# A change to a kernel

A Trainium2 kernel in Tile. Each change is traced through the code before it is run; then its result is given, and at the end why.

## The inputs

From the reference program:

~~~python
kernel_name = 'mk_adj_preln_d1_adj_256_f98fdc'
def setup_inputs(seed: int = 0):
    np.random.seed(seed)
    _w = jnp.asarray
    def _rec_inputs():
        import jax
        import jax.numpy as jnp
        _gk = jax.random.key(seed)
        x = -0.0005207 + 1.001 * jax.random.normal(jax.random.fold_in(_gk, 1), (3327, 256), jnp.float32)
        _a = jax.random.bernoulli(jax.random.fold_in(_gk, 2), 0.00120228, (3327, 3327))
        _a = jnp.logical_or(_a, jnp.eye(3327, dtype=bool))
        _af = _a.astype(jnp.float32)
        _af = _af * jax.random.uniform(jax.random.fold_in(_gk, 3), (3327, 3327), jnp.float32, 0.05, 1)
        adj = _af
        return x, adj
    x, adj = _rec_inputs()
    def _L0_gnn_setup():
        import jax, jax.numpy as jnp
        import numpy as np
        D_IN = 256
        D_ATTN = 64
        STEPS = 2
        TOP_P = 0.9
        TAU = 1.0
        LN_EPS = 1e-05
        N_NODES = 8192
        def _top_p_attention(X, W1, W2, W3):
            q = X @ W1.T @ W2.T
            k = X @ W3.T
            logits = q @ k.T / TAU
            probs = jax.nn.softmax(logits, axis=-1)
            idx = jnp.argsort(-probs, axis=-1)
            sp = jnp.take_along_axis(probs, idx, axis=-1)
            cs = jnp.cumsum(sp, axis=-1)
            keep_sorted = cs - sp < TOP_P
            rows = jnp.arange(probs.shape[0])[:, None]
            mask = jnp.zeros(probs.shape, dtype=bool).at[rows, idx].set(keep_sorted)
            A = probs * mask
            return A / jnp.maximum(A.sum(-1, keepdims=True), 1e-12)
        key = jax.random.key(seed)
        ks = jax.random.split(key, 8)
        N, d, da, steps = (N_NODES, D_IN, D_ATTN, STEPS)
        X = jax.random.normal(ks[0], (N, d), dtype=jnp.float32)
        S = jax.random.uniform(ks[1], (N, N), dtype=jnp.float32)
        W1 = jax.random.normal(ks[2], (da, d), dtype=jnp.float32) / np.sqrt(d)
        W2 = jax.random.normal(ks[3], (da, da), dtype=jnp.float32) / np.sqrt(da)
        W3 = jax.random.normal(ks[4], (da, d), dtype=jnp.float32) / np.sqrt(d)
        U1 = jax.random.normal(ks[5], (steps, d, d), dtype=jnp.float32) / np.sqrt(d)
        U2 = jax.random.normal(ks[6], (steps, d, d), dtype=jnp.float32) / np.sqrt(d)
        ln_g = jnp.ones((d,), dtype=jnp.float32)
        ln_b = jnp.zeros((d,), dtype=jnp.float32)
        return {'X': X, 'S': S, 'W1': W1, 'W2': W2, 'W3': W3, 'U1': U1, 'U2': U2, 'ln_g': ln_g, 'ln_b': ln_b}
    _L0_gnn_all = _L0_gnn_setup()
    _L0_gnn_in = {k: v for k, v in _L0_gnn_all.items() if k in ('W1', 'W2', 'W3', 'U1', 'U2', 'ln_g', 'ln_b', )}
    del _L0_gnn_all
    return {
        "x": x,
        "adj": adj,
        "L0_gnn_W1": _L0_gnn_in["W1"],
        "L0_gnn_W2": _L0_gnn_in["W2"],
        "L0_gnn_W3": _L0_gnn_in["W3"],
        "L0_gnn_U1": _L0_gnn_in["U1"],
        "L0_gnn_U2": _L0_gnn_in["U2"],
        "L0_gnn_ln_g": _L0_gnn_in["ln_g"],
        "L0_gnn_ln_b": _L0_gnn_in["ln_b"],
    }
~~~

## The kernel

This version passes the check below. Parts that the changes do not touch are left out, as marked.

~~~python
import math
from contextlib import ExitStack
import concourse.bass as bass
import concourse.tile as tile
from concourse import mybir
# ... lines 6 to 11 stand in the diff
AF = mybir.ActivationFunctionType
ALU = mybir.AluOpType
AX = mybir.AxisListType
PSUM = bass.MemoryType.PSUM
P = 128
N = 3327
D = 256
DA = 64
NT = (N + P - 1) // P
NP = NT * P
ND = D // P
# ... lines 23 to 27 left out
assert 0.1 * SCALE / N > 2.0 ** -15
@with_exitstack
def search_graph_layer(
# ... lines 31 to 35 left out
    w2t: bass.AP,
    w3t: bass.AP,
    u1t: bass.AP,
    u2t: bass.AP,
# ... lines 40 to 42 left out
):
    nc = tc.nc
    const = ctx.enter_context(tc.tile_pool(name="const", bufs=1))
    nodes = ctx.enter_context(tc.tile_pool(name="nodes", bufs=1))
    epool = ctx.enter_context(tc.tile_pool(name="e", bufs=4))
    scan = ctx.enter_context(tc.tile_pool(name="scan", bufs=1))
    adjp = ctx.enter_context(tc.tile_pool(name="adjp", bufs=2))
    tpool = ctx.enter_context(tc.tile_pool(name="tpool", bufs=2))
    row = ctx.enter_context(tc.tile_pool(name="row", bufs=2))
    small = ctx.enter_context(tc.tile_pool(name="small", bufs=4))
    ps_l = ctx.enter_context(tc.tile_pool(name="ps_l", bufs=2, space=PSUM))
    ps_t = ctx.enter_context(tc.tile_pool(name="ps_t", bufs=2, space=PSUM))
    ps_a = ctx.enter_context(tc.tile_pool(name="ps_a", bufs=1, space=PSUM))
    ps_r = ctx.enter_context(tc.tile_pool(name="ps_r", bufs=1, space=PSUM))
    ps_m = ctx.enter_context(tc.tile_pool(name="ps_m", bufs=2, space=PSUM))
# ... lines 58 to 67 left out
    ident = const.tile([P, P], F32, tag="ident", name="ident")
    make_identity(nc, ident)
    w1 = const.tile([P, ND, DA], F32, tag="w1", name="w1")
    w3 = const.tile([P, ND, DA], F32, tag="w3", name="w3")
    w2 = const.tile([DA, DA], F32, tag="w2", name="w2")
# ... lines 73 to 75 left out
    u1 = const.tile([P, 2, ND, D], F32, tag="u1", name="u1")
    u2 = const.tile([P, 2, ND, D], F32, tag="u2", name="u2")
# ... lines 78 to 97 left out
    def transposed(rows):
        pt = ps_t.tile([P, 4, P], F32, tag="pt", name="pt")
        for c in range(ND):
            nc.tensor.transpose(pt[:, c, :], rows[:, c * P : (c + 1) * P], ident)
        xT = row.tile([P, ND, P], F32, tag="xT", name="xT", bufs=4)
        nc.scalar.copy(xT, pt[:, :ND, :])
        return xT
    def weights(xa, t, z):
        xT = transposed(xa[:, t, :D])
        pq = ps_m.tile([P, D], F32, tag="pm", name="pq")
# ... lines 108 to 111 left out
        pq2 = ps_m.tile([P, D], F32, tag="pm", name="pq2")
        nc.tensor.matmul(pq2[:DA, :P], w2, q1, start=True, stop=True)
        qT = row.tile([DA, P], F32, tag="qT", name="qT")
        nc.scalar.copy(qT, pq2[:DA, :P])
        e = epool.tile([P, NP], F32, tag="e", name="e")
        for j in range(0, NP, 512):
            w = min(512, NP - j)
            pl = ps_l.tile([P, 512], F32, tag="pl", name="pl")
# ... lines 120 to 127 left out
    def nucleus(es, z):
# ... lines 129 to 135 left out
        low = small.tile([P, 2], I32, tag="low", name="low")
# ... lines 137 to 139 left out
        for k in range(BITS - 1, -1, -1):
            nc.vector.tensor_scalar(ncand, cand, -1.0, None, ALU.mult)
            for a in range(n):
                ja = scan.tile([P, NP], U8, tag="ja", name="ja")
                nc.scalar.activation(ja, es[a], AF.Relu, bias=ncand[:, a : a + 1],
                                     accum_out=over[:, a : a + 1])
                jv = scan.tile([P, NP], U8, tag="jv", name="jv")
                nc.vector.tensor_scalar(jv, es[a], cand[:, a : a + 1], None, ALU.is_ge, ALU.add,
                                        accum_out=cnt[:, a : a + 1])
# ... lines 149 to 158 left out
        for a in range(n):
            c = slice(a, a + 1)
            e = es[a]
            nc.vector.scalar_tensor_tensor(e, e, cand[:, c], e, ALU.is_ge, ALU.mult,
                                           accum_out=mass[:, c])
# ... lines 164 to 173 left out
    def attend(e, xa, dst):
        pa = ps_a.tile([P, D + 1], F32, tag="pa", name="pa")
        for j0 in range(0, NT, 4):
            w = min(4, NT - j0)
            pt = ps_t.tile([P, 4, P], F32, tag="pt", name="pt")
            for j in range(w):
                nc.tensor.transpose(pt[:, j, :], e[:, (j0 + j) * P : (j0 + j + 1) * P], ident)
            eT = tpool.tile([P, 4, P], F32, tag="eT", name="eT", bufs=3)
# ... lines 182 to 188 left out
    def diffuse(xf, t, w, dst):
        pr = ps_r.tile([P, D + 1], F32, tag="pr", name="pr")
        half = NT // 2
        for h in range(2):
            at = adjp.tile([P, half, P], F32, tag="at", name="at")
# ... lines 194 to 208 left out
    def finish(t, xf2, xa2):
# ... lines 210 to 215 left out
        pz = ps_m.tile([P, D], F32, tag="pm", name="pz")
        for i, (xT, u, n) in enumerate(parts):
# ... lines 218 to 222 left out
        xr = row.tile([P, D], F32, tag="xr", name="xr")
# ... lines 224 to 232 left out
    for step in range(2):
        xa = (x0, xa1)[step]
        xf = (x0, xf1)[step]
        for t in range(NT):
            xT = transposed(xa[:, t, :D])
            pk = ps_m.tile([P, D], F32, tag="pm", name="pk")
# ... lines 239 to 242 left out
        def start(g):
            z = small.tile([P, 2], F32, tag="z", name="z")
            return z, [weights(xa, t, z[:, i : i + 1]) for i, t in enumerate(groups[g])]
        ready = start(0)
        for g, ts in enumerate(groups):
# ... lines 248 to 251 left out
            for t in ts:
                if step == 0:
                    diffuse(xf, t, D + 1, xf1[:, t, :])
                else:
                    xf2s.append(row.tile([P, D], F32, tag="xf2", name="xf2"))
                    diffuse(xf, t, D, xf2s[-1])
            nucleus(es, z)
            for i, t in enumerate(ts):
                if step == 0:
                    attend(es[i], xa, xa1[:, t, :D])
                else:
                    xa2 = row.tile([P, D], F32, tag="xa2", name="xa2")
                    attend(es[i], xa, xa2)
# ... lines 265 to 269 left out
NSEG = -(-NP // SEG)
# ... lines 271 to 277 left out
HALF = NT // 2
# ... lines 279 to 281 left out
HALVES = 7
FIRST = 8 * P
CUT = 4
AD = 4
DIRECT = 4
LIST = 16
KT = DIRECT + 2
# ... lines 289 to 294 stand in the diff
    const = ctx.enter_context(tc.tile_pool(name="const", bufs=1))
    nodes = ctx.enter_context(tc.tile_pool(name="nodes", bufs=1))
    scan = ctx.enter_context(tc.tile_pool(name="scan", bufs=1))
    adjp = ctx.enter_context(tc.tile_pool(name="adjp", bufs=3))
    tpool = ctx.enter_context(tc.tile_pool(name="tpool", bufs=3))
    row = ctx.enter_context(tc.tile_pool(name="row", bufs=1))
    dram = ctx.enter_context(tc.tile_pool(name="dram", bufs=1, space=bass.MemoryType.DRAM))
    small = ctx.enter_context(tc.tile_pool(name="small", bufs=4))
    ps_l = ctx.enter_context(tc.tile_pool(name="ps_l", bufs=2, space=PSUM))
    ps_t = ctx.enter_context(tc.tile_pool(name="ps_t", bufs=2, space=PSUM))
    ps_a = ctx.enter_context(tc.tile_pool(name="ps_a", bufs=1, space=PSUM))
    ps_r = ctx.enter_context(tc.tile_pool(name="ps_r", bufs=1, space=PSUM))
    V, G, S, PE = nc.vector, nc.gpsimd, nc.scalar, nc.tensor
    rows_of = lambda t: min(P, N - t * P)
    valid = lambda t: 0 <= t < NT
# ... lines 310 to 321 stand in the diff
    for t0 in range(0, NT, 2):
        nc.sync.dma_start(
            x0[:, t0 : t0 + 2], x[t0 * P : (t0 + 2) * P].rearrange("(t p) d -> p t d", p=P)
# ... lines 325 to 347 stand in the diff
    for k, c in enumerate((-0.5, 0.5, -1.0, -0.5)):
        G.memset(half[:, k : k + 1], c)
    law = const.tile([P, 7, NT], F32, tag="law", name="law")
    one = const.tile([P, 8], F32, tag="one", name="one")
    for k, c in enumerate((1.0, -1.0, 5.0e-4, SQG[1], SQK[1], math.log(10.0), LNY, 1.0e-12)):
        G.memset(one[:, k : k + 1], c)
    of_s = const.tile([P, 4], F32, tag="of_s", name="of_s")
    for k, c in enumerate((SQG[0], SQG[2], -SQK[0], -SQK[2])):
        G.memset(of_s[:, k : k + 1], c)
    ones = const.tile([P, 1], F32, tag="ones", name="ones")
    G.memset(ones, 1.0)
    fl = const.tile([P, 1], F32, tag="fl", name="fl")
    G.memset(fl, 0.0)
    gsum = const.tile([DA, DA + 1], F32, tag="gsum", name="gsum")
    G.memset(gsum, 0.0)
    krs = const.tile([P, 2, DA + 1], F32, tag="krs", name="krs")
    G.memset(krs[:, :, DA : DA + 1], 1.0)
    upto = const.tile([P, P], F32, tag="upto", name="upto")
    G.memset(upto, 1.0)
    G.affine_select(upto, upto, pattern=[[1, P]], compare_op=ALU.is_gt, fill=0.0, base=0,
                    channel_multiplier=-1)
    place = const.tile([P, P], F32, tag="place", name="place")
    G.iota(place, pattern=[[1, P]], base=0, channel_multiplier=0, allow_small_or_imprecise_dtypes=True)
    part = const.tile([P, 1], F32, tag="part", name="part")
    G.iota(part, pattern=[[1, 1]], base=0, channel_multiplier=1, allow_small_or_imprecise_dtypes=True)
    back = const.tile([P, NT], F32, tag="back", name="back")
    G.iota(back, pattern=[[-1, NT]], base=NONE, channel_multiplier=-NT, allow_small_or_imprecise_dtypes=True)
    lists = const.tile([P, NT, LIST + 1], F32, tag="lists", name="lists")
    over = const.tile([P, NT], F32, tag="over", name="over")
    index = const.tile([P, NT, DIRECT + 1], I32, tag="index", name="index")
    ax = dram.tile([NT, P, D], F32, tag="ax", name="ax")
    bx = dram.tile([P, NT, D + 1], F32, tag="bx", name="bx")
# ... lines 380 to 390 stand in the diff
        V.bn_stats(st, rows)
        V.bn_aggr(mv, st)
        return mv
# ... lines 394 to 398 left out
    def transposed(rows, pt=None, xT=None):
        if pt is None:
            pt = ps_t.tile([P, 4, P], F32, tag="pt", name="pt")
        for c in range(ND):
            PE.transpose(pt[:, c, :], rows[:, c * P : (c + 1) * P], ident)
        if xT is None:
            xT = tpool.tile([P, ND, P], F32, tag="xT", name="xT", bufs=2)
# ... lines 406 to 456 stand in the diff
        ms = small.tile([P, 9], F32, tag="ms", name="ms")
        col = lambda k: ms[:, k : k + 1]
        V.scalar_tensor_tensor(mq[:, : DA + 1], mq[:, : DA + 1], 1.0, mq[:, DA + 1 :], ALU.mult, ALU.mult,
                               accum_out=col(1))
        minus = mq[:, 2 * DA + 1 :]
        G.tensor_tensor(col(2), col(1), half[:, 1:2], ALU.pow)
        G.tensor_scalar(ms[:, 3:7], of_s, col(2), 1.0e-4, ALU.mult, ALU.add)
# ... lines 464 to 470 stand in the diff
        for few in filter(len, few_of):
# ... lines 472 to 478 stand in the diff
            V.tensor_copy(law[:, 2, few[0] : few[-1] + 1 : 2], mq[:, : len(few), DA])
            for k, t in enumerate(few):
                V.scalar_tensor_tensor(mq[:, k, : DA + 1], mq[:, k, : DA + 1], 1.0, mq[:, k, DA + 1 :],
                                       ALU.mult, ALU.mult, accum_out=at(1, t, t + 1))
            yield
        a, b = ts[0], ts[-1] + 1
        s, var, m = (at(k, a, b) for k in range(3))
        S.activation(s, var, AF.Ln, bias=con(7))
        S.activation(s, s, AF.Exp, scale=0.5)
        for k, c in ((3, SQG[0]), (4, SQG[2]), (5, -SQK[0]), (6, -SQK[2])):
            G.tensor_scalar(at(k, a, b), s, c, 1.0e-4, ALU.mult, ALU.add)
        G.tensor_tensor(at(4, a, b), at(4, a, b), var, ALU.add)
        G.tensor_tensor(at(4, a, b), at(4, a, b), m, ALU.add)
        G.tensor_scalar(m, m, 0.25, LNY - 0.25 * math.log(0.1 / N), ALU.mult, ALU.add)
        G.tensor_scalar(var, var, 0.125, None, ALU.mult)
        G.tensor_tensor(var, var, m, ALU.add)
    def law_of(t):
# ... lines 496 to 527 stand in the diff
        S.activation(r["za"], r["za"], AF.Copy, accum_out=r["Z"])
        S.activation(col(0), r["Z"], AF.Ln)
        S.activation(col(2), col(0), AF.Relu, scale=-0.25, bias=ms(7))
        S.activation(col(2), col(2), AF.Exp, scale=-1.0, bias=con(6))
        S.activation(col(3), col(2), AF.Square, bias=con(3))
        S.activation(col(9), col(3), AF.Exp, scale=ms(3), bias=ms(8))
# ... lines 534 to 536 left out
    def through(e, f, guess, sign, total):
        ja = scan.tile([P, NP], U8, tag="ja", name="ja")
        S.activation(ja, e, f, bias=guess, scale=sign, accum_out=total)
    def measured_once(r):
        e, ms = r["e"], r["ms"]
        col = guessed(r, small.tile([P, 17], F32, tag="g", name="g"))
        S.activation(col(4), col(2), AF.Square, bias=con(4))
        S.activation(col(11), col(4), AF.Identity, scale=ms(5), bias=ms(6))
        S.activation(col(1), col(0), AF.Exp, scale=-1.0, bias=con(5))
        G.tensor_scalar(col(7), col(9), 0.5, None, ALU.mult)
        G.tensor_scalar(col(8), col(9), 0.5 * NP, None, ALU.mult)
# ... lines 548 to 557 left out
        S.activation(col(6), col(4), AF.Ln, scale=col(1), bias=con(2))
        S.activation(col(3), col(4), AF.Square, scale=col(1), bias=con(1))
        S.activation(col(3), col(3), AF.Ln, scale=0.5, bias=col(10))
        S.activation(col(3), col(3), AF.Identity, scale=-1.0, bias=col(6))
        S.activation(col(3), col(3), AF.Exp, scale=col(11))
        yield
        V.tensor_scalar(col(5), oa[:, 1:2], NP - 31.0, BIG, ALU.is_gt, ALU.mult)
# ... lines 565 to 568 left out
    def measured_twice(r):
        e, ms = r["e"], r["ms"]
        col = guessed(r, small.tile([P, 18], F32, tag="g", name="g"))
        S.activation(col(1), col(0), AF.Exp, scale=-1.0, bias=con(5))
        S.activation(col(11), col(2), AF.Square, bias=con(4))
# ... lines 574 to 584 left out
        S.activation(col(6), col(4), AF.Ln, scale=col(1), bias=con(2))
        S.activation(col(13), col(6), AF.Exp, scale=col(11), bias=col(7))
# ... lines 587 to 598 left out
        S.activation(col(2), d1, AF.Abs, scale=col(1), bias=con(1))
        S.activation(col(2), col(2), AF.Ln, scale=0.2, bias=col(10))
        S.activation(col(3), d1, AF.Ln, scale=col(1), bias=con(2))
# ... lines 602 to 609 left out
        S.activation(col(16), col(2), AF.Exp, scale=col(11), bias=col(6))
# ... lines 611 to 613 left out
    def settle(step, t, r):
        e, col, Z = r["e"], r["col"], r["Z"]
# ... lines 616 to 619 left out
        V.scalar_tensor_tensor(w, e, col(16), e, ALU.is_lt, ALU.mult, accum_out=d2)
# ... lines 621 to 627 left out
        at = lambda k: rec[:, step, k, t : t + 1]
# ... lines 629 to 655 left out
        V.tensor_reduce(at(2), cum[:, :n], AX.X, ALU.max)
    def prove(step):
# ... lines 658 to 667 left out
        n = N - (NT - 1) * P
# ... lines 669 to 678 left out
    class Sums:
        def __init__(self, step, live, xa, ahead):
            self.step, self.live, self.xa, self.ahead = step, live, xa, ahead
            self.turned, self.eT, self.out = 0, {}, {}
        def turn(self, g, made):
            while self.turned <= min(g + self.ahead, PARTS * (made + 1) - 1):
                t, k = divmod(self.turned, PARTS)
                e, j0 = self.live[self.step, t]["e"], 4 * k
                w = min(4, NT - j0)
                pt = ps_t.tile([P, 4, P], F32, tag="pt", name="pt")
                for j in range(w):
                    PE.transpose(pt[:, j, :], e[:, (j0 + j) * P : (j0 + j + 1) * P], ident)
                eT = tpool.tile([P, 4, P], F32, tag="eT", name="eT", bufs=3)
                S.copy(eT[:, :w, :], pt[:, :w, :])
                self.eT[self.turned] = eT
                self.turned += 1
        def sum(self, g):
            t, k = divmod(g, PARTS)
            if k == 0:
# ... lines 698 to 705 stand in the diff
                return t, (self.pa, self.live.pop((self.step, t))["ra"])
            n = rows_of(t)
            dst = row.tile([P, D], F32, tag="xa", name="xa", bufs=2)
            if n < P:
                V.memset(dst, 0.0)
            S.activation(dst[:n], self.pa[:n], AF.Copy, scale=self.live.pop((self.step, t))["ra"][:n])
            return t, dst
    def listed():
        pieces = [(t, j0, min(size, NT - j0)) for t in range(NT) for size in (HALF if t < HALVES else AD,)
                  for j0 in range(0, NT, size)]
        def asked(t, j0, n):
            at = (roomy[(2 * t + j0 // HALF) % 4] if t < HALVES else
                  adjp.tile([P, AD, P], F32, tag="at", name="at", bufs=2))
            nc.sync.dma_start(at[:, :n], adj[t, :, j0 : j0 + n, :])
            return at
        ahead = asked(*pieces[0])
        for k, (t, j0, n) in enumerate(pieces):
            at = ahead
# ... lines 724 to 727 left out
            V.tensor_reduce(fm[:, j0 : j0 + n], at[:, :n], AX.X, ALU.max, apply_absolute_value=True)
# ... lines 729 to 738 left out
            of = small.tile([P, LIST], F32, tag="of", name="of", bufs=2)
            V.tensor_scalar(of[:, DIRECT:], ls[:, DIRECT:LIST], 0.0, None, ALU.is_gt, ALU.add,
                            accum_out=over[:, t : t + 1])
            done.append(t)
            yield
    def packed(t):
        assert t in done
        ls, ov = lists[:, t, :], over[:, t : t + 1]
        pb = ps_t.tile([P, 4, P], F32, tag="pt", name="pb")
        PE.matmul(pb[:, 0, :1], upto, ov, start=True, stop=True)
        S.copy(ls[:, LIST:], pb[:, 0, :1])
        yield
        ohs[t] = oh = small.tile([P, P], F32, tag="oh", name="oh", bufs=2)
# ... lines 752 to 756 left out
        po = ps_t.tile([P, 4, P], F32, tag="pt", name="po")
# ... lines 758 to 763 left out
        of = small.tile([P, LIST], F32, tag="of", name="of", bufs=2)
        V.scalar_tensor_tensor(of[:, :n], place[:, :n], nth, lo, ALU.is_equal, ALU.mult, accum_out=nth)
        G.tensor_scalar(index[:, t, DIRECT:], nth, -1.0, float(NONE), ALU.mult, ALU.add)
    def adjacent(t):
        acs[t] = ac = adjp.tile([P, KT, P], F32, tag="ac", name="ac", bufs=2)
        rows = adj.rearrange("t p j r -> (t p j) r")
# ... lines 770 to 784 left out
    def fetched(table, t, w):
        xgs[t] = xg = adjp.tile([P, KT - 1, D + 1], F32, tag="xg", name="xg", bufs=2)
        rows = table.rearrange("p j d -> (p j) d")
# ... lines 788 to 791 left out
    def diffuse(ac, xg, own, w):
        pr = ps_r.tile([P, 2 * D], F32, tag="pr", name="pr")
        for k in range(KT):
            PE.matmul(pr[:, :w], ac[:, k, :], own if k == KT - 1 else xg[:, k, :w],
# ... lines 796 to 799 left out
    def first_end(t):
        aT = transposed(live.pop(("r", t)))
        yield
        pz = ps_r.tile([P, 2 * D], F32, tag="pr", name="pz")
        for c in range(ND):
            PE.matmul(pz, aT[:, c, :], u2[:, c].rearrange("p n d -> p (n d)"), start=c == 0, stop=c == ND - 1)
        S.copy(xw[:, t, :], pz[:, D:])
        sv = row.tile([P, D], F32, tag="sv", name="sv", bufs=2)
        S.copy(sv, pz[:, :D])
        G.tensor_tensor(sv, sv, x0[:, t, :], ALU.add)
        yield
        nc.sync.dma_start(sx[t], sv)
        yield from prep(aT, t)
    def finish(t, y, pa, ra):
        V.scalar_tensor_tensor(y, pa, ra, y, ALU.mult, ALU.add)
# ... lines 815 to 817 left out
        xr = row.tile([P, D], F32, tag="xr", name="xr", bufs=1)
        nc.sync.dma_start(xr, x[t * P : (t + 1) * P])
# ... lines 820 to 823 left out
        if t == NT - 1:
            G.tensor_tensor(xr, xr, bet, ALU.add)
            V.scalar_tensor_tensor(y, y, mv[:, 0:1], gam, ALU.subtract, ALU.mult)
            V.scalar_tensor_tensor(y, y, rstd, xr, ALU.mult, ALU.add)
        else:
            G.tensor_scalar(y, y, rstd, nm, ALU.mult, ALU.add)
            G.tensor_tensor(y, y, gam, ALU.mult)
            G.tensor_tensor(xr, xr, bet, ALU.add)
            G.tensor_tensor(y, y, xr, ALU.add)
        h = min(P, N - t * P)
        nc.sync.dma_start(out[t * P : t * P + h], y[:h])
    def proof():
        prove(1)
        yield
        pf = ps_t.tile([P, 4, P], F32, tag="pt", name="pf")
# ... lines 839 to 845 stand in the diff
            next(work, None)
    def returned(work):
        while True:
# ... lines 849 to 861 stand in the diff
                for c in range(ND):
                    PE.matmul(pzs[h], hT[:, 2 * s + h, c, :], u1[:, c].rearrange("p n d -> p (n d)"),
                              start=c == 0, stop=c == ND - 1)
            yield
            for h, pz in enumerate(pzs):
                t = 2 * s + h
                u = uh[:, t % 4, :] if t < NT - 4 else uk[:, t % 3, :]
# ... lines 869 to 874 stand in the diff
             for e in (wide, es[2]) for k in range(2)]
# ... lines 876 to 886 stand in the diff
            mv = small.tile([P, 2, 2], F32, tag="mv2", name="mv2", bufs=4)
            rn = small.tile([P, 2, 2], F32, tag="rn2", name="rn2", bufs=3)
# ... lines 889 to 896 left out
            scaled[q] = rn
        if 5 <= q < 15:
            run(lister, 1)
        if 0 <= q - 2 < HALF:
# ... lines 901 to 910 stand in the diff
            made[k] = pk
        if 0 <= q - 1 < HALF:
            k, rn = q - 1, scaled.pop(q - 1)
            pt = ps_t.tile([P, 4, P], F32, tag="pt", name="pt")
            for h in range(2):
                t = 2 * k + h
                S.activation(x0[:, t, :], x0[:, t, :], AF.Relu, bias=rn[:, 1, h : h + 1], scale=rn[:, 0, h : h + 1])
# ... lines 918 to 927 stand in the diff
            run(begun[0], 1)
        if q in (9, 12):
            run(begun[q // 3 - 2], 1)
# ... lines 931 to 948 stand in the diff
        own = row.tile([P, D + 1], F32, tag="own", name="own", bufs=2)
        nc.sync.dma_start(*((own[:, :D], vx[:, t, :]) if step else (own, bx[:, t, :])))
        s1 = row.tile([P, D], F32, tag="s1", name="s1", bufs=4)
        nc.sync.dma_start(s1, (sx if step else ax)[t])
        if step == 0:
            nc.sync.dma_start(cx[t], acs[t].rearrange("p k r -> p (k r)"))
        own_of[t] = own, s1
        yield
    def spread(step, t):
# ... lines 958 to 960 left out
        own, s1 = own_of.pop(t)
        a, w = acs.pop(t), D + 1 - step
        pr = yield from diffuse(a, xgs.pop(t), own[:, :w], w)
# ... lines 964 to 970 left out
        else:
            live["f", t] = s1
    def refetch(t):
        acs[t] = adjp.tile([P, KT, P], F32, tag="ac", name="ac", bufs=2)
        nc.sync.dma_start(acs[t].rearrange("p k r -> p (k r)"), cx[t])
        yield from fetched(vx, t, D)
# ... lines 977 to 996 left out
    for step in range(2):
        sums = Sums(step, live, xw if step else x0, AHEAD[step])
        for i in range(-1, NT + 2):
            if step == 0 and i == NT - 3:
                begun = [weights(1, t, live, False) for t in range(3)]
            if step == 1 and i == -1:
                ordered.append(len(trace))
            if step == 1 and i == -1:
                run(begun[0])
                prove(0)
                for e in es[4:]:
                    G.memset(e[:, N:NP], 0.0)
            work.update(
                n=work["m"],
                c=work["d"],
                d=settle(step, i, live[step, i]) if valid(i) else none,
                m=measured(step, live[step, i + 1]) if valid(i + 1) else none,
                s=spread(step, i - 2 + 2 * step) if valid(i - 2 + 2 * step) else none,
                w=later.pop((step, i + 2), none),
# ... lines 1016 to 1020 left out
                h=gathered(i) if step == 0 and valid(i) else none,
                b=none if step else product, q=none, v=proof() if step and i == NT else work.get("v", none),
# ... lines 1023 to 1033 stand in the diff
            if step == 0 and i == 0:
                work["w"] = begun[2]
            for k in range(PARTS):
# ... lines 1037 to 1040 left out
                for c in ({**OPEN, **LAST} if step else BEGIN).get(i, PLAN[step])[k]:
                    at = len(trace)
                    next(work[c], None)
                    if c == "g" and not step and len(trace) > at:
                        gate = next(n for n in reversed(trace[:at]) if n.engine == S.engine)
                        issue = next(n for n in trace[at:] if n.engine == G.engine)
# ... lines 1047 to 1049 left out
                for n in BLOCKS[step].get(k, (0,)) if summing else ():
                    ended = sums.sum(g + n)
                    if ended and step == 0:
                        live["r", ended[0]] = ended[1]
                    elif ended:
                        work["f"] = finish(ended[0], live.pop(("f", ended[0])), *ended[1])
            if step == 1 and i == -1:
                run(work["m"])
            if step == 0 and i == -1:
                G.memset(es[2][:, N:NP], 0.0)
            if step and i < 1:
                next(fetching)
            for c in ("lcnwqsepb" if i > -1 else "cnwqsepb") if step else "ocmwqseph" + "b" * (i > 0):
                run(work[c])
# ... lines 1064 to 1070 stand in the diff
        queue = [i for i in trace[since:until] if i.engine == engine]
        for one_, next_ in zip(queue, queue[1:]):
            tc.add_manual_dep(next_, one_.name, IN_ORDER, reason="order of the text")
# ... lines 1074 to 1081 left out
def kernel(x, adj, L0_gnn_W1, L0_gnn_W2, L0_gnn_W3, L0_gnn_U1, L0_gnn_U2, L0_gnn_ln_g, L0_gnn_ln_b):
    import numpy as np
    import concourse.bacc as bacc
    from concourse.bass_utils import run_bass_kernel_spmd
    xp = np.zeros((NP, D), np.float32)
    xp[:N] = np.asarray(x)
    ap = np.zeros((NP, NP), np.float32)
    ap[:N, :N] = np.asarray(adj)
    given = {
# ... lines 1091 to 1093 left out
        "w2t": np.asarray(L0_gnn_W2).T,
        "w3t": np.asarray(L0_gnn_W3).T,
        "u1t": np.asarray(L0_gnn_U1).transpose(0, 2, 1),
        "u2t": np.asarray(L0_gnn_U2).transpose(0, 2, 1),
# ... lines 1098 to 1106 left out
    args.append(nc.dram_tensor("out_0", (N, D), F32, kind="ExternalOutput").ap())
# ... lines 1108 to 1111 left out
~~~

## The check

Each version is built for the chip and then run in the instruction-level simulator with its race detector on. The run must end, and the outputs must be finite and agree with the reference within bounds. A version can fail by a data race, a semaphore race, a deadlock, NaN or inf, wrong values, a read of memory that it has not written, or a refusal by the build. The simulator fills memory that was never written with NaN and refuses most reads of bytes that still belong to an earlier tile. Tile gives a tile its slot at its first write; tiles of one tag take their slots in the order in which the code first writes them, while other ready work may be reordered; a deadlock over slots is found when the kernel is built.

## Change 1, to the kernel above

~~~diff
--- before.py
+++ after.py
@@ -6,6 +6,7 @@
 from concourse.masks import make_identity
 from concourse._compat import with_exitstack
 F32 = mybir.dt.float32
+F32R = mybir.dt.float32r
 I32 = mybir.dt.int32
 I16 = mybir.dt.int16
 U8 = mybir.dt.uint8
@@ -289,6 +290,7 @@
 BEHIND = mybir.DependencyInfo(mybir.DependencyClass.Sync, mybir.DependencyReason.DATA)
 IN_ORDER = mybir.DependencyInfo(mybir.DependencyClass.NoSync, mybir.DependencyReason.DATA)
 NONE = NP - 1
+SPOOLED = NT - 4
 @with_exitstack
 def guess_graph_layer(ctx, tc, x, adj, w1t, w2t, w3t, u1t, u2t, ln_g, ln_b, out, flag):
     nc = tc.nc
@@ -310,12 +312,11 @@
     S.preload_act_table_set("natural_log_exp_and_others")
     x0 = nodes.tile([P, NT, D], F32, tag="x0", name="x0")
     xw = nodes.tile([P, NT, D], F32, tag="xw", name="xw")
-    both = nodes.tile([P, 2, HALF, P], F32, tag="both", name="both")
-    after = nodes.tile([P, HALF, P], F32, tag="after", name="after")
+    keys = nodes.tile([P, NP], F32R, tag="keys", name="keys")
+    asks = nodes.tile([P, HALF, P], F32, tag="asks", name="asks")
     low, high = slice(0, DA), slice(DA, P)
-    keys_of = lambda step, a: after[(low, high)[a]] if step else both[(low, high)[a], a]
     query_at = lambda t: (high, low)[t % 2]
-    query_of = lambda t: both[query_at(t), t % 2, t // 2, :]
+    query_of = lambda t: asks[query_at(t), t // 2, :]
     es = [nodes.tile([P, NP], F32, tag=f"e{k}", name=f"e{k}") for k in range(4)]
     es += [x0.rearrange("p t d -> p (t d)")[:, k * NP : (k + 1) * NP] for k in range(2)]
     rrs = nodes.tile([P, NT], F32, tag="rrs", name="rrs")
@@ -325,23 +326,31 @@
         )
     ident = const.tile([P, P], F32, tag="ident", name="ident")
     make_identity(nc, ident)
-    wk = const.tile([P, ND, 3 * DA], F32, tag="wk", name="wk")
+    wk = const.tile([P, ND, P], F32, tag="wk", name="wk")
     w1r = w1t.rearrange("(c p) a -> p c a", p=P)
     w3r = w3t.rearrange("(c p) a -> p c a", p=P)
-    for k, src in enumerate((w3r, w1r, w3r)):
-        nc.scalar.dma_start(wk[:, :, k * DA : (k + 1) * DA], src)
-    w2d = const.tile([P, P], F32, tag="w2d", name="w2d")
-    for h in range(2):
-        for c in range(2):
-            nc.sync.dma_start(w2d[h * DA : (h + 1) * DA, c * DA : (c + 1) * DA], w2t)
+    wl = row.tile([P, ND, P], F32, tag="sv", name="wl", bufs=2)
+    w2 = row.tile([DA, DA], F32, tag="xr", name="w2", bufs=1)
+    nc.scalar.dma_start(wl[:, :, :DA], w1r)
+    nc.scalar.dma_start(wl[:, :, DA:], w3r)
+    nc.scalar.dma_start(w2, w2t)
+    nc.scalar.dma_start(wk[:, :, :DA], w3r)
+    pw = ps_t.tile([P, 4, P], F32, tag="pt", name="pw")
+    for c in range(ND):
+        PE.transpose(pw[:, c, :], wl[:, c, :], ident)
+    w1 = row.tile([DA, ND, P], F32, tag="xa", name="w1", bufs=2)
+    S.copy(w1, pw[:DA, :ND, :])
+    pw = ps_t.tile([P, 4, P], F32, tag="pt", name="pw")
+    for c in range(ND):
+        PE.matmul(pw[:, c, :DA], w1[:, c, :], w2, start=True, stop=True)
+    S.copy(wk[:, :, DA:], pw[:, :ND, :DA])
     u1 = const.tile([P, ND, 2, D], F32, tag="u1", name="u1")
-    u2 = const.tile([P, ND, 2, D], F32, tag="u2", name="u2")
+    u2 = u1
     gam = const.tile([P, D], F32, tag="gam", name="gam")
     bet = const.tile([P, D], F32, tag="bet", name="bet")
     uh = es[3][:, : 4 * (2 * D + 1)].rearrange("p (n d) -> p n d", n=4)
-    uk = after.rearrange("p j r -> p (j r)")[:, : 3 * (2 * D + 1)].rearrange("p (n d) -> p n d", n=3)
-    for u in (uh, uk):
-        G.memset(u[:, :, 2 * D :], 1.0)
+    uk = xw[:, 6:13].rearrange("p t d -> p (t d)")[:, : 3 * (2 * D + 1)].rearrange("p (n d) -> p n d", n=3)
+    G.memset(uh[:, :, 2 * D :], 1.0)
     for e in (es[0], es[1], es[3]):
         G.memset(e[:, N:NP], 0.0)
     half = const.tile([P, 4], F32, tag="half", name="half")
@@ -380,11 +389,15 @@
     vx = dram.tile([P, NT, D], F32, tag="vx", name="vx")
     sx = dram.tile([NT, P, D], F32, tag="sx", name="sx")
     cx = dram.tile([NT, P, KT * P], F32, tag="cx", name="cx")
-    qm = const.tile([P, 2, 2 * DA + 2], F32, tag="qm", name="qm")
+    kx = dram.tile([P, NP], F32, tag="kx", name="kx")
+    qm = const.tile([P, 2, 2, 2 * DA + 2], F32, tag="qm", name="qm")
+    G.memset(qm, 0.0)
+    for step in range(2):
+        for h, rows in enumerate((high, low)):
+            G.tensor_copy(qm[rows, step, h, :DA], ident[rows, rows])
     rec = const.tile([P, 2, 4, NT], F32, tag="rec", name="rec")
     bb = const.tile([P, TOPK + 1], F32, tag="bb", name="bb")
     G.memset(bb[:, 0:1], 0.0)
-    w2x = const.tile([P, P], F32, tag="w2x", name="w2x")
     def spread_of(rows):
         st = small.tile([P, 6], F32, tag="bn", name="st")
         mv = small.tile([P, 2], F32, tag="mv", name="mv")
@@ -406,51 +419,47 @@
         S.copy(xT, pt[:, :ND, :])
         return xT
     def prep(xT, t):
-        j, h = divmod(t, 2)
         pk = ps_t.tile([P, 4, P], F32, tag="pt", name="pk")
         for c in range(ND):
-            PE.matmul(pk[:, 0, :], wk[:, c, h * DA : h * DA + P], xT[:, c, :], start=c == 0, stop=c == ND - 1)
+            PE.matmul(pk[:, 0, :], wk[:, c, :], xT[:, c, :], start=c == 0, stop=c == ND - 1)
         if t in COUNTED:
             for c in range(ND):
                 PE.matmul(pk[:, 1, :DA], xT[:, c, :], wk[:, c, :DA], start=c == 0, stop=c == ND - 1)
-        kp = (low, high)[h]
         kr = krs[:, t // 2 % 2, :]
         if t in COUNTED:
             S.copy(kr[:, :DA], pk[:, 1, :DA])
-        S.copy(after[kp, j, :], pk[kp, 0, :])
-        S.copy(query_of(t), pk[query_at(t), 0, :])
+        kq = tpool.tile([P, P], F32, tag="kq", name="kq", bufs=2)
+        kt = keys[:, t * P : (t + 1) * P] if t >= SPOOLED else tpool.tile([P, P], F32R, tag="kt", name="kt", bufs=2)
+        S.copy(kt[low], pk[low, 0, :])
+        S.copy(kq, pk[:, 0, :])
+        yield
+        V.tensor_tensor(kt[high], kq[low], kt[low].bitcast(F32), ALU.subtract)
+        nc.sync.dma_start(query_of(t), kq[high])
+        if t < SPOOLED:
+            nc.sync.dma_start(kx[:, t * P : (t + 1) * P], kt.bitcast(F32))
         if t not in COUNTED:
             return
-        yield
         pg = ps_t.tile([P, 4, P], F32, tag="pt", name="pg")
         PE.matmul(pg[:DA, 0, : DA + 1], kr[:, :DA], kr, start=True, stop=True)
         gt = small.tile([DA, DA + 1], F32, tag="gt", name="gt", bufs=2)
         S.copy(gt, pg[:DA, 0, : DA + 1])
         G.tensor_tensor(gsum, gsum, gt, ALU.add)
     def moments(step, gram):
-        gs = small.tile([DA, DA + 1], F32, tag="gs", name="gs", bufs=1)
         n = sum(rows_of(t) for t in COUNTED)
-        V.tensor_scalar(gs, gram, 1.0 / n, None, ALU.mult)
+        at = qm[low, step, 1, DA:]
+        V.tensor_scalar(at[:, 1 : DA + 1], gram[:, :DA], 1.0 / n, None, ALU.mult)
+        V.tensor_scalar(at[:, 0:1], gram[:, DA : DA + 1], 1.0 / n, None, ALU.mult)
+        V.tensor_scalar(at[:, DA + 1 :], gram[:, DA : DA + 1], -1.0 / n, None, ALU.mult)
+        V.tensor_copy(qm[high, step, 0, DA:], at)
+    def fetch(step, t):
+        q2 = tpool.tile([P, P], F32, tag="q2", name="q2", bufs=2)
+        for rows in (low, high):
+            nc.sync.dma_start(q2[rows], query_of(t))
+        fetched_q[step, t] = q2
+    def project(step, t):
         pq = ps_t.tile([P, 4, P], F32, tag="pt", name="pq")
-        PE.matmul(pq[:, 0, : DA + 1], w2x[:DA, :], gs, start=True, stop=True)
-        V.tensor_copy(qm[:, step, :DA], w2d[:, :DA])
-        V.tensor_copy(qm[:, step, DA : DA + 1], pq[:, 0, DA : DA + 1])
-        V.tensor_copy(qm[:, step, DA + 1 : 2 * DA + 1], pq[:, 0, :DA])
-        V.tensor_scalar(qm[:, step, 2 * DA + 1 :], pq[:, 0, DA : DA + 1], -1.0, None, ALU.mult)
-    def project(step, t, queries=True, law=True):
-        qp = query_at(t)
-        pq = ps_t.tile([P, 4, P], F32, tag="pt", name="pq")
-        pm = pq[:, 1:3, :].rearrange("p a b -> p (a b)")[:, : 2 * DA + 2]
-        qT = ms = None
-        if queries:
-            PE.matmul(pq[:, 0, :], w2d[qp, :], query_of(t), start=True, stop=True)
-        if law:
-            PE.matmul(pm, query_of(t), qm[qp, step, :], start=True, stop=True)
-        if queries:
-            qT = tpool.tile([P, P], F32, tag="qT", name="qT", bufs=3)
-            S.copy(qT, pq[:, 0, :])
-        if not law:
-            return qT, ms
+        pm = pq[:, :2, :].rearrange("p a b -> p (a b)")[:, : 2 * DA + 2]
+        PE.matmul(pm, asks[:, t // 2, :], qm[:, step, t % 2, :], start=True, stop=True)
         mq = small.tile([P, 2 * DA + 2], F32, tag="mq", name="mq", bufs=2)
         S.copy(mq, pm)
         yield
@@ -464,7 +473,7 @@
         G.tensor_scalar(col(7), col(1), 0.5, minus, ALU.mult, ALU.subtract)
         G.tensor_scalar(col(7), col(7), 0.25, LNY - 0.25 * math.log(0.1 / N), ALU.mult, ALU.add)
         G.tensor_scalar(col(8), col(1), minus, col(4), ALU.subtract, ALU.add)
-        return qT, col
+        return col
     def laws(ts):
         at = lambda k, a, b: law[:, k, a:b]
         few_of = [ts[h::2][n : n + 3] for n in range(0, len(ts), 3) for h in range(2)]
@@ -472,7 +481,7 @@
             pq = ps_t.tile([P, 4, P], F32, tag="pt", name="pq")
             pm = pq.rearrange("p a b -> p (a b)")[:, : 3 * (2 * DA + 2)].rearrange("p (t n) -> p t n", t=3)
             for k, t in enumerate(few):
-                PE.matmul(pm[:, k, :], query_of(t), qm[query_at(t), 1, :], start=True, stop=True)
+                PE.matmul(pm[:, k, :], asks[:, t // 2, :], qm[:, 1, t % 2, :], start=True, stop=True)
             wide = scan.tile([P, NP], F32, tag="w", name="wide")
             mq = wide[:, : 3 * (2 * DA + 2)].rearrange("p (t n) -> p t n", t=3)
             V.tensor_copy(mq[:, : len(few)], pm[:, : len(few)])
@@ -496,32 +505,31 @@
         return lambda k: law[:, {7: 1, 8: 4}.get(k, k), t : t + 1]
     def weights(step, t, live, known=True):
         r = dict(Z=rec[:, step, 3, t : t + 1])
-        qT, r["ms"] = yield from project(step, t, law=known and not step)
+        r["ms"] = None
+        if known and not step:
+            r["ms"] = yield from project(step, t)
         if known and step:
             r["ms"] = law_of(t)
+        q2 = fetched_q.pop((step, t))
+        qT = tpool.tile([P, 2, P], F32R, tag="qT", name="qT", bufs=2)
+        V.tensor_copy(qT[:, 0, :], q2)
+        V.tensor_tensor(qT[:, 1, :], q2, qT[:, 0, :].bitcast(F32), ALU.subtract)
         yield
         r["ms"] = r["ms"] or early.get(t)
         r["e"] = e = es[(2, 3, 0, 1, 4, 5)[t % 6] if step else t % 4]
-        r["za"] = za = small.tile([P, CUT + 1], F32, tag="za", name="za")
+        r["za"] = za = small.tile([P, CUT], F32, tag="za", name="za")
         live[step, t] = r
-        w = HALF * P
-        wd = w // CUT
+        wd = NP // CUT
         for n in range(CUT):
             c = n * wd
-            pl = ps_l.tile([P, 2, 512], F32, tag="pl", name="pl")
-            for a in range(2):
-                p = slice(a * DA, (a + 1) * DA)
-                PE.matmul(pl[:, a, :wd], qT[p, :],
-                          keys_of(step, a).rearrange("p a b -> p (a b)")[:, c : c + wd],
-                          start=True, stop=True)
+            pl = ps_l.tile([P, 2 * 512], F32, tag="pl", name="pl")
+            for a, b in ((0, 512), (512, wd)):
+                for k in range(2):
+                    PE.matmul(pl[:, a:b], qT[:, k, :], keys[:, c + a : c + b], start=k == 0, stop=k == 1)
+            w = min(wd, N - c)
+            S.activation(e[:, c : c + w], pl[:, :w], AF.Exp, accum_out=za[:, n : n + 1])
             if n < CUT - 1:
-                S.activation(e.rearrange("p (a n) -> p a n", a=2)[:, :, c : c + wd], pl[:, :, :wd],
-                             AF.Exp, accum_out=za[:, n : n + 1])
                 yield
-            else:
-                S.activation(e.rearrange("p (a n) -> p a n", a=2)[:, :, c : w - 1], pl[:, :, : wd - 1],
-                             AF.Exp, accum_out=za[:, n : n + 1])
-                S.activation(e[:, w - 1 : w], pl[:, 0, wd - 1 : wd], AF.Exp, accum_out=za[:, n + 1 :])
     def guessed(r, g):
         r["col"] = col = lambda k: g[:, k : k + 1]
         ms = r["ms"]
@@ -698,8 +706,7 @@
                 self.pa = ps_a.tile([P, 2 * D], F32, tag="pa", name="pa")[:, :D]
             eT = self.eT.pop(g)
             for c in range(4 * k, min(4 * k + 4, NT)):
-                j = c % HALF * 2 + c // HALF
-                PE.matmul(self.pa, eT[:, c - 4 * k, :], self.xa[:, j, :], start=c == 0, stop=c == NT - 1)
+                PE.matmul(self.pa, eT[:, c - 4 * k, :], self.xa[:, c, :], start=c == 0, stop=c == NT - 1)
             if k < PARTS - 1:
                 return None
             if self.step:
@@ -839,7 +846,7 @@
         PE.matmul(pf[:1, 0, :1], fl, ones, start=True, stop=True)
         V.tensor_copy(flag, pf[:1, 0, :1])
     own_of = {}
-    live, ohs, acs, xgs, done, early = {}, {}, {}, {}, [], {}
+    live, ohs, acs, xgs, done, early, fetched_q = {}, {}, {}, {}, [], {}, {}
     none = iter(())
     def run(work, n=99):
         for _ in range(n):
@@ -849,13 +856,15 @@
             try:
                 next(work)
             except StopIteration as end:
-                return end.value[1]
+                return end.value
     hT = xw.rearrange("p t (c r) -> p t c r", r=P)
     def products():
         for s in range(HALF):
             if s % 2 or s == HALF - 1:
-                pl = ps_l.tile([P, 2, 512], F32, tag="pl", name="pz")
-                pzs = [pl[:, h, :] for h in range(2)]
+                pl = ps_l.tile([P, 2 * 512], F32, tag="pl", name="pz")
+                pzs = [pl[:, h * 512 : (h + 1) * 512] for h in range(2)]
+                if s == HALF - 2:
+                    G.memset(uk[:, :, 2 * D :], 1.0)
             else:
                 pzs = [ps_r.tile([P, 2 * D], F32, tag="pr", name="pz"), ps_a.tile([P, 2 * D], F32, tag="pa", name="pz")]
             for h in range(2):
@@ -869,6 +878,9 @@
                 (V.tensor_copy if s < 4 or s % 2 else S.copy)(u[:, : 2 * D], pz)
                 nc.sync.dma_start(ax[t], u[:, :D])
                 nc.sync.dma_start(bx[:, t, :], u[:, D:])
+            if s == HALF - 1:
+                for n in range(2):
+                    nc.sync.dma_start(u2[:, :, n], u2t[n].rearrange("(c p) e -> p c e", p=P))
             yield
     wide = scan.tile([P, NP], F32, tag="w", name="wide")
     roomy = [e[:, k * HALF * P : (k + 1) * HALF * P].rearrange("p (j r) -> p j r", r=P)
@@ -876,11 +888,13 @@
     lister, product = listed(), products()
     begun = [weights(0, t, live, False) for t in range(3)]
     pgram = ps_a.tile([P, 2 * D], F32, tag="pa", name="pgram")
-    scaled, turned, made = {}, {}, {}
+    scaled, turned, made, raw = {}, {}, {}, {}
     for q in range(HALF + 5):
         if 0 <= q - 3 < HALF:
             k, pk = q - 3, made.pop(q - 3)
-            V.tensor_copy(both[:, :, k, :], pk[:, :2, :])
+            raw[k] = kq = tpool.tile([P, 2, P], F32, tag="kq", name="kq", bufs=2)
+            S.copy(keys[low, 2 * k * P : (2 * k + 2) * P], pk[low, :2, :].rearrange("p t r -> p (t r)"))
+            V.tensor_copy(kq, pk[:, :2, :])
             if 2 * k in COUNTED:
                 V.tensor_copy(krs[:, k % 2, :DA], pk[:, 2, :DA])
         if q < HALF:
@@ -901,10 +915,8 @@
             k, pt = q - 2, turned.pop(q - 2)
             S.copy(hT[:, 2 * k : 2 * k + 2].rearrange("p t c r -> p (t c) r"), pt)
             pk = ps_t.tile([P, 4, P], F32, tag="pt", name="pk")
-            for h in range(2):
-                for c in range(ND):
-                    PE.matmul(pk[:, h, :], wk[:, c, h * DA : h * DA + P], hT[:, 2 * k + h, c, :],
-                              start=c == 0, stop=c == ND - 1)
+            for c in range(ND):
+                PE.matmul(pk[:, :2, :], wk[:, c, :], hT[:, 2 * k : 2 * k + 2, c, :], start=c == 0, stop=c == ND - 1)
             if 2 * k in COUNTED:
                 for c in range(ND):
                     PE.matmul(pk[:, 2, :DA], hT[:, 2 * k, c, :], wk[:, c, :DA], start=c == 0, stop=c == ND - 1)
@@ -918,10 +930,18 @@
                 for c in range(ND):
                     PE.transpose(pt[:, 2 * h + c, :], x0[:, t, c * P : (c + 1) * P], ident)
             turned[k] = pt
+        if 0 <= q - 4 < HALF:
+            k, kq = q - 4, raw.pop(q - 4)
+            at = keys[:, 2 * k * P : (2 * k + 2) * P]
+            V.tensor_tensor(at[high], kq[low].rearrange("p t r -> p (t r)"), at[low].bitcast(F32), ALU.subtract)
+            for h in range(2):
+                nc.sync.dma_start(query_of(2 * k + h), kq[high, h, :])
         if 0 <= q - 4 < HALF and 2 * (q - 4) in COUNTED:
             k = q - 4
             kr = krs[:, k % 2, :]
             PE.matmul(pgram[:DA, : DA + 1], kr[:, :DA], kr, start=2 * k == COUNTED[0], stop=2 * k == COUNTED[-1])
+        if q in (5, 8, 11):
+            fetch(0, q // 3 - 1)
         if q == 6:
             run(begun[0], 1)
         if q in (8, 11, 14):
@@ -931,18 +951,12 @@
         if q == 5:
             for n in range(2):
                 nc.sync.dma_start(u1[:, :, n], u1t[n].rearrange("(c p) e -> p c e", p=P))
-        if q == 10:
-            pw = ps_t.tile([P, 4, P], F32, tag="pt", name="pw")
-            PE.transpose(pw[:, 0, :], w2d, ident)
-            S.copy(w2x, pw[:, 0, :])
     moments(0, pgram[:DA, : DA + 1])
     for k in range(3):
-        early[k] = returned(project(0, k, queries=False))
+        early[k] = returned(project(0, k))
     live[0, 0]["ms"] = early[0]
     run(begun[0])
     run(packed(0))
-    for n in range(2):
-        nc.sync.dma_start(u2[:, :, n], u2t[n].rearrange("(c p) e -> p c e", p=P))
     nc.sync.dma_start(gam, ln_g.to_broadcast([P, D]))
     nc.sync.dma_start(bet, ln_b.to_broadcast([P, D]))
     def asked_for(step, t):
@@ -1023,11 +1037,16 @@
                 l=laws(range(3, NT)) if step and i == -1 else work["l"] if step and i == 0 else none,
             )
             if i >= 0 and valid(i + 3):
+                fetch(step, i + 3)
                 later[step, i + 3] = weights(step, i + 3, live)
                 work["q"] = itertools.islice(later[step, i + 3], 2 - step)
             if step == 0 and i >= NT - 2 and i < NT + 1:
                 work["w"] = itertools.islice(begun[i - NT + 2], CUT - 1)
+            if step == 0 and i == NT - 2:
+                for a, b in ((0, 7), (7, 13), (13, SPOOLED)):
+                    nc.sync.dma_start(keys[:, a * P : b * P].bitcast(F32), kx[:, a * P : b * P])
             if step == 0 and i >= NT - 3 and i < NT:
+                fetch(1, i - NT + 3)
                 work["q"] = itertools.islice(begun[i - NT + 3], 1)
             if i == -1:
                 work["w"] = begun[1] if step == 0 else itertools.chain(begun[1], begun[2])
@@ -1064,7 +1083,7 @@
             if step == 0 and i == NT:
                 moments(1, gsum)
                 for t in range(3):
-                    live[1, t]["ms"] = returned(project(1, t, queries=False))
+                    live[1, t]["ms"] = returned(project(1, t))
     run(work["f"])
     for engine, since, until in ((PE.engine, begin, None), (S.engine, begin, None), (V.engine, begin, None),
                                  (G.engine, begin, None), (nc.sync.engine, begin, ordered[0])):
~~~

### Trace

1. Hunks in order.
 a. Adds `F32R` and `SPOOLED = NT - 4` (22).
 b. `both` and `after` give way to `keys` [P,3328] F32R and `asks` [P,13,128]; `query_of` points into `asks`.
 c. `wk` shrinks to 128 columns and is built from `wl`, `w2`, `w1` (row tags sv, xr, xa) through two `pt` tiles. `w2d` goes, `u2 = u1`, and `uk` moves into `xw`.
 d. DRAM `kx` is added; `qm` becomes [P,2,2,130] and is zeroed; `w2x` goes.
 e. `prep` writes tiles `kq`, `kt`, `keys`, `asks`, `kx`.
 f. `moments`, `project` and `laws` are reworked, and `fetch` fills `q2` (bufs=2).
 g. `weights`: `qT` becomes [P,2,P] F32R, `bufs=2` (was 3); `pl` keeps two banks; `za` becomes [P,4].
 h. `sum` indexes `c` directly.
 i. `returned`, `products`, and the prologue's `raw` stage with `fetch(0, ...)`.
 j. Main loop: `fetch`, and reload of `keys` from `kx` at i == 24.

2. Constants. NT = 26, HALF = 13, NP = 3328. In bytes per partition, `both` + `after` = 13312 + 6656 and `keys` + `asks` = 13312 + 6656. The rest: wk -512, u2 -4096, w2d and w2x -1024, qm +1040, kq +2048, kt +1024, q2 +1024, qT from 1536 to 2048 (+512), gs -260. The net is slightly negative, so no space fault arises here.

3. Is the combined weight right? `PE.transpose(pw[:, c, :], wl[:, c, :], ident)` puts W1's chunk on partitions 0..63, and `w1[:, c, :]` against `w2` gives W1ᵀ·W2ᵀ for that chunk. Both halves of `wl` are loaded first. Each of the two `start=True` matmuls is a complete sum in its own columns. The Trainium skill's PSUM page says that flag clears the bits of the bank, not the data, so the first result stays. Sound.

4. Does the zero half of `qm` meet NaN in `asks`? `G.memset(qm, 0.0)` comes first. Even t uses high rows with h = 0, odd t uses low with h = 1, matching `query_at`. `project(0, k)` follows the whole prologue, where all 26 queries are sent, so both halves of `asks[:, t // 2, :]` are finite. Columns DA.. hold mean, Gram matrix and minus mean, the old order. Closed by the memset and by that order.

5. Is the split product right? `keys` low holds the rounded key and high its residue; `q2` holds the query in both halves; `qT` holds the rounded query and its residue. The sum over 128 rows and k = 0, 1 gives all four partial products. The `tensor_tensor` inputs are both in low, with output in high, so no two inputs start in different quadrants. Pieces are 0:512 and 512:832, one bank each, with separate starts. The last activation covers 831 columns and leaves the zero at column 3327. `za` gets all four columns. Sums now pair column block c with row block c, which fits the new natural order.

6. Are prologue keys ready? The high part of pair k is made at q = k + 4. The first chunk needs tiles 0..6, pairs 0..3, made by q = 7 and used from q = 8. The second needs pair 6 (q = 10), used at 11; the third needs pair 9 (q = 13), used at 14. `fetch(0, 0)` at q = 5 reads queries sent at q = 4. Closed.

7. Is the `q2` ring of two sufficient? Main loop: `fetch(step, i + 3)` and the reading `work["q"]` share an iteration. Prologue: fetched at 5, 8, 11; read at 6, 9, 12. By itself it holds, if the `V.tensor_copy(qT...)` that reads it can run.

8. Is the `qT` ring of two sufficient? In steady state tile i+3 is made by "q" in iteration i and read by "w" in i+1, while "q" makes the next: two live. The three early generators need a separate count.
 With `known=False` a generator runs thus: next 1 writes `qT`; nexts 2, 3, 4 issue chunks 0, 1, 2; next 5 issues chunk 3, which still reads `qT[:, k, :]`.

9. Prologue: `begun[0]` writes its `qT` at q = 6, `begun[1]` at 9, `begun[2]` at 12. Chunk 3 of `begun[0]` is issued only after the loop. The third `qT` must wait for it. Can other work pass the blocked copy? That depends on where `begin` is set, which is left out. If it lies after the prologue, ready work may pass and this place resolves. No finding rests here.

10. The turn from step 0 to step 1, by hand:
 - i = 23: `itertools.islice(begun[i - NT + 3], 1)` makes qT of tile 0 (slot A).
 - i = 24: qT of tile 1 (slot B); "w" is `islice(begun[0], CUT - 1)`, three nexts, chunks 0, 1, 2 of tile 0. Chunk 3 stays unissued.
 - i = 25: the first write of qT of tile 2; "w" issues chunks 0..2 of tile 1.
 - i = 26: "w" issues chunks 0..2 of tile 2.
 - i = 27: none of the printed assignments gives "w" a generator.
 - step 1, i = -1: `run(begun[0])` issues chunk 3 of tile 0; `itertools.chain(begun[1], begun[2])` issues the others.
 At i = 25 both slots are held by tiles with a reader still to come. The third tile needs slot A, freed only after chunk 3 of tile 0. The old `bufs=3` covered exactly this.

11. Can reordering save it? The closing loop walks `(PE.engine, begin, None)` and `(V.engine, begin, None)` and adds `tc.add_manual_dep(next_, one_.name, IN_ORDER, ...)` between neighbours. So the PE order is chunks 0..2 of tile 2 (i = 26), then chunk 3 of tile 0 (step 1). The cycle: third `qT` write → slot A → chunk 3 of tile 0 → PE order → chunk 0 of tile 2 → third `qT`. A second cycle runs through Vector: the blocked `V.tensor_copy(qT[:, 0, :], q2)` stands before the `V.tensor_tensor(kt[high], ...)` of the last keys, which chunk 3 reads. `begin` is unseen, but for any value at or before the main loop these orders hold.

12. Remaining places. `kx` for tiles up to 21 must be complete at the i = 24 reload. The line that starts `first_end` is left out, though NT + 2 as loop end fits tile i - 2. Tiles 22..25 are then written after the last step-0 reader at i = 23. `u2 = u1` is reloaded after the last product matmul in the text, and tile tracking orders that write behind the reads. DMAs into `keys` go through `bitcast(F32)`, so no cast is asked of the sync queue. Whether the builder accepts an F32R matmul operand filled that way, the Trainium skill does not say.

13. Weighing. The arithmetic, layout and key timing close. The `qT` ring does not: three tiles are live across the step boundary on two slots, with PE order fixed against the release. This is independent of timing and should be met while the schedule is built, as a deadlock over slots. The remaining doubt is mostly the hidden `begin` and the F32R rules.

Verdict before the run: it deadlocks (chance of passing: 9 in 100).

### Result

The version deadlocked.

~~~text
DeadlockException: Deadlock detected!
Tile xr_9972 (needed by I-9973, InstDMACopy from kernel.py::826) is waiting for a slot of tag 'xr' (without tag= or offset=, a tile's tag is its name) of pool 'row' (bufs=1); all of that tag's slots are held by xr_9726.
Tile q2_9335 (needed by I-9336, InstDMACopy from kernel.py::457) is waiting for a slot of tag 'q2' (without tag= or offset=, a tile's tag is its name) of pool 'tpool' (bufs=2); all of that tag's slots are held by q2_8581, q2_9203.
Tile qT_8767 (needed by I-8768, InstTensorCopy from kernel.py::515) is waiting for a slot of tag 'qT' (without tag= or offset=, a tile's tag is its name) of pool 'tpool' (bufs=2); all of that tag's slots are held by qT_8246, qT_8524.
Tile ac_9149 (needed by I-9150, InstDMACopy from kernel.py::989) is waiting for a slot of tag 'ac' (without tag= or offset=, a tile's tag is its name) of pool 'adjp' (bufs=2); all of that tag's slots are held by ac_8667, ac_9123.
If the tiles on a line above must be live at the same time, raise bufs= for their tag or give some of them another tag.
  line 1127, in kernel: with tile.TileContext(nc) as tc:
~~~

## Trying a fix

Step 10 found this: qT_8767 is likely tile 2's, with qT_8246 and qT_8524 held for chunk 3 of tiles 0 and 1; `bufs=2` set it off. Lines xr_9972, q2_9335 and ac_9149 look consequent. Tile 2's early `qT` needs a third place, found in idle tag `xr`.

~~~diff
--- before.py
+++ after.py
@@ -512,5 +512,8 @@
             r["ms"] = law_of(t)
         q2 = fetched_q.pop((step, t))
-        qT = tpool.tile([P, 2, P], F32R, tag="qT", name="qT", bufs=2)
+        if t == 2 and not known:
+            qT = row.tile([P, 2, P], F32R, tag="xr", name="qT", bufs=1)
+        else:
+            qT = tpool.tile([P, 2, P], F32R, tag="qT", name="qT", bufs=2)
         V.tensor_copy(qT[:, 0, :], q2)
         V.tensor_tensor(qT[:, 1, :], q2, qT[:, 0, :].bitcast(F32), ALU.subtract)
~~~

Tiles 0 and 1 keep the two `qT` slots, and tile 2 takes `xr`, 1024 bytes as before, so space is unchanged. Between `w2` and the first `finish` of step 1 nothing printed uses `xr`; chunk 3 of tile 2 is issued at i = -1, before that `finish`. The prologue gains the same third place. Remaining risks are a hidden user of `xr`, the F32R keys filled through a bitcast, and value bounds never reached so far. Chance of passing: 66 in 100.

The patched version passed the check.

The run, which was not on a chip, confirms the cause: with tile 2's `qT` in `xr` the deadlock over slots is gone. The patch cures the fault and keeps the whole change. It gives up a little freedom: the first `xr` load of `finish` has to wait for tile 2's last chunk in step 1. That left-out lines leave `xr` free was a guess, which the pass supports. Setting `bufs=3` on `qT` again, as the message suggests, takes 1024 bytes more per partition.

## Why change 1 failed

The deciding rule comes from the check and the message: a tag may have no more live tiles than `bufs`, unless a slot can be freed without waiting for the tile that wants it. Before the change `bufs=3` on `qT` gave each of the three early generators its own slot. Chunk 3 could then wait for step 1 under the order that the `IN_ORDER` edges fix.

On a chip. The build stops while the instructions are being ordered, so no program exists and nothing reaches a chip.

The trace in hindsight. Step 10 decided it, with step 11 closing the cycle through the `IN_ORDER` edges; both hold. Step 9 and part of step 11 rested on the unseen value of `begin`. The result settles this as far as needed: the waiting tile is likely a late one, so the build likely got past the prologue's three `qT` tiles, and the fixed main-loop order fits the message. The value of `begin` itself stays unseen. Step 7's reserve was right: `q2` appears in the message, yet the patched version passes with its two slots. Step 12's doubt about F32R operands filled through `bitcast` is settled for the build and the simulator, since the patched version keeps them.

To carry over. When a tile tag's `bufs` is lowered or its tiles live longer, count the live tiles where generators are begun early and left short of their last reader, here across the step boundary, and follow the dependencies, forced engine orders among them, from the blocked write to that reader.
